# A change to a kernel

A Trainium2 kernel in raw Bass. Each change is traced through the code before it is run; then its result is given, and at the end why.

## The inputs

From the reference program:

~~~python
kernel_name = 'mk_seq_postln_d1_jaxref_r4_d61c99'
~~~

The reference program's inputs, by name, type and shape:

~~~text
L0_attn_x: float32 [8, 1024, 512]
L0_attn_wq: float32 [512, 512]
L0_attn_wk: float32 [512, 512]
L0_attn_wv: float32 [512, 512]
L0_attn_wout: float32 [512, 512]
L0_attn_lambda_q1: float32 [64]
L0_attn_lambda_q2: float32 [64]
L0_attn_lambda_k1: float32 [64]
L0_attn_lambda_k2: float32 [64]
L0_attn_subln_weight: float32 [128]
L0_ffn_gate_w: float32 [64, 512]
L0_ffn_w1: float32 [64, 352, 512]
L0_ffn_w2: float32 [64, 512, 352]
L0_ffn_w3: float32 [64, 352, 512]
L0_ffn_sw1: float32 [704, 512]
L0_ffn_sw2: float32 [512, 704]
L0_ffn_sw3: float32 [704, 512]
~~~

## The kernel

This version passes the check below. Parts that the changes do not touch are left out, as marked.

~~~python
from contextlib import ExitStack
import numpy as np
import concourse.bass as bass
from concourse import mybir
F32 = mybir.dt.float32
F32R = mybir.dt.float32r
BF16 = mybir.dt.bfloat16
I32 = mybir.dt.int32
U32 = mybir.dt.uint32
ALU = mybir.AluOpType
ACT = mybir.ActivationFunctionType
AX = mybir.AxisListType
P = 128
BATCH, SEQ, DIM = 8, 1024, 512
TOKENS = BATCH * SEQ
KD = DIM // P
HALF = 64
SUBS = DIM // HALF
HEADS = SUBS // 2
VD = 2 * HALF
FREQ = HALF // 2
GROUP = P // FREQ
LAMBDA_INIT = 0.8 - 0.6 * float(np.exp(-0.3 * 12))
SCALE = 1.0 / (128**-0.5)
EPS = 1e-5
EXPERTS, TOPK, CAP, INTER = 64, 6, 128, 352
SHARED = 704
CHUNK = 512
DMA = 16
class Stage:
    def __init__(self, nc, name):
        self.nc, self.name, self.stack = nc, name, ExitStack()
    def __enter__(self):
        return self
    def __exit__(self, *error):
        return self.stack.__exit__(*error)
    def sbuf(self, name, shape, dt=F32):
        return self.stack.enter_context(self.nc.sbuf_tensor(f"{self.name}_{name}", shape, dt))
    def psum(self, name, shape, dt=F32):
        return self.stack.enter_context(self.nc.psum_tensor(f"{self.name}_{name}", shape, dt))
    def sem(self, name):
        return self.stack.enter_context(self.nc.semaphore(f"{self.name}_{name}"))
def split_product(nc, out, lhs, rhs, first, last):
    nc.tensor.matmul(out, lhs[0], rhs[0], start=first, stop=False)
    nc.tensor.matmul(out, lhs[0], rhs[1], start=False, stop=False)
    return nc.tensor.matmul(out, lhs[1], rhs[0], start=False, stop=last)
def project(nc, x_t, w_qk, w_v, rope_plain, rope_cross, q_parts, k_parts, v_parts):
    x_view = x_t.rearrange("(k p) t -> p k t", p=P)
    with Stage(nc, "proj") as st:
# ... lines 50 to 83 left out
        PAIRS = 2 * SUBS // GROUP
        VT = CHUNK // P
        chunks = 2 * BATCH
        with nc.Block() as block:
# ... lines 88 to 152 left out
            def _(dve):
# ... lines 154 to 161 left out
                def qk_low(c, m):
                    dve.wait_ge(hi_done, PAIRS * c + m + 1)
                    nc.vector.tensor_tensor(out_lo[m % 2][:], turned[m % 2][:], out_hi[m % 2][:].bitcast(F32), ALU.subtract).then_inc(lo_done, 1)
                def v_low(c, m):
                    dve.wait_ge(v_hi_done, VT * c + m + 1)
                    nc.vector.tensor_tensor(v_out[m % 2][:, :, 1, :], ps_v[m % 2][:], v_out[m % 2][:, :, 0, :].bitcast(F32), ALU.subtract).then_inc(v_lo_done, 1)
                with dve.Fori(0, BATCH) as b:
                    for half in range(2):
# ... lines 170 to 172 left out
                        for m in range(PAIRS):
# ... lines 174 to 177 left out
                            for src, table, dst, sem in ((0, plain, by_real, real_done), (1, cross, by_imag, imag_done)):
                                nc.vector.tensor_tensor(
                                    dst[i][:],
                                    ps_qk[i][:, src : src + 1, :].to_broadcast([P, 2, CHUNK]),
                                    table[m // 2][:, :, cols],
                                    ALU.mult,
                                ).then_inc(sem if src == 0 else qk_read, 1)
                            dve.wait_ge(real_done, n + 1)
                            dve.wait_ge(qk_read, n + 3)
                            nc.vector.tensor_tensor(turned[i][:], by_real[i][:], by_imag[i][:], ALU.add).then_inc(turned_done, 1)
                            if m:
                                qk_low(c, m - 1)
# ... lines 190 to 220 left out
                                    (x_hi[half][:, k, toks], x_lo[half][:, k, toks]),
                                    (wv[0][:, k, :], wv[1][:, k, :]),
                                    k == 0, k == KD - 1)
                            last.then_inc(v_done, 1)
def attend(nc, q_parts, k_parts, v_parts, x, lambdas, subln, w_out, gate_t, ident_in, before_in, empty_slots, x1, x1_parts, total, slots):
    TILES = SEQ // P
    QT = 4
    QUADS = 2 * HEADS
    STEPS = QUADS * QT
    DIFF, TURN, LOW, VALUE, BACK, SQUARE, OUT, GATE, ROUTE, PLACE, SLOT = 1, 2, 3, 6, 9, 10, 24, 28, 30, 32, 34
    VALUE_TILES = [(0, 1, 2, 3), (4, 5, 6), (7,)]
    HALF_TILES = TILES // 2
    LOADS_QK = 8
    BIG = 1.0e6
    with Stage(nc, "att") as st:
        q_buf = [st.sbuf(f"q{i}", [P, 2, CHUNK], F32R) for i in range(2)]
        k_buf = [st.sbuf(f"k{i}", [P, 2, SEQ], F32R) for i in range(2)]
        v_buf = [st.sbuf(f"v{i}", [P, TILES, 2 * VD], F32R) for i in range(2)]
        prob = [[st.sbuf(f"prob{s}{i}", [P, SEQ]) for i in range(2)] for s in range(2)]
# ... lines 240 to 268 left out
        before = st.sbuf("before", [P, P], BF16)
        ones = st.sbuf("ones", [P, P], BF16)
        zeros = st.sbuf("zeros", [P, DIM])
        iota_i = st.sbuf("iota_i", [P, EXPERTS], I32)
        iota = st.sbuf("iota", [P, EXPERTS])
        token_i = st.sbuf("token_i", [P, 1], I32)
        token = st.sbuf("token", [P, 1])
# ... lines 276 to 280 left out
        x_in = [st.sbuf(f"x_in{i}", [P, DIM]) for i in range(2)]
        summed = st.sbuf("summed", [P, DIM])
        stats = st.sbuf("stats", [P, 6])
        mean_var = st.sbuf("mean_var", [P, 2])
        var_eps = st.sbuf("var_eps", [P, 1])
        neg_mean = st.sbuf("neg_mean", [P, 1])
# ... lines 287 to 294 left out
        top_val = st.sbuf("top_val", [P, 8])
        top_idx = st.sbuf("top_idx", [P, 8], U32)
        chosen = [st.sbuf(f"chosen{i}", [P, TOPK]) for i in range(2)]
        hit = st.sbuf("hit", [P, TOPK, EXPERTS])
# ... lines 299 to 303 left out
        hit_pos = st.sbuf("hit_pos", [P, TOPK, EXPERTS])
        pos_k = st.sbuf("pos_k", [P, TOPK])
# ... lines 306 to 315 left out
        POS = slice(P, P + EXPERTS)
        weights_in, lam_loaded, consts_in, pads_out = (st.sem(n) for n in ("weights_in", "lam_loaded", "consts_in", "pads_out"))
        held = st.sem("held")
# ... lines 319 to 332 left out
        y_done, sum_done, stats_done, mv_done = (st.sem(n) for n in ("y_done", "sum_done", "stats_done", "mv_done"))
        ln_step, ln_done, x1_done = st.sem("ln_step"), st.sem("ln_done"), st.sem("x1_done")
# ... lines 335 to 338 left out
        route_step, chosen_done, hit_step, mask_done = (st.sem(n) for n in ("route_step", "chosen_done", "hit_step", "mask_done"))
        pos_done, pos_read, seen_done, hit_pos_done, pos_k_done = (st.sem(n) for n in ("pos_done", "pos_read", "seen_done", "hit_pos_done", "pos_k_done"))
        slot_step, slot_done, token_done, entry_free = (st.sem(n) for n in ("slot_step", "slot_done", "token_done", "entry_free"))
        scattered = [st.sem(f"scattered{i}") for i in range(QT)]
        SETUP_POOL, SETUP_DVE = 6, 8
        ROUTE_STEPS, HIT_STEPS, SLOT_STEPS, RMS_STEPS, LN_STEPS = 4, 3, 4, 4, 3
        SCATTER = DMA * TOPK
        TILES_ALL = TOKENS // P
        def turns(mode):
            return range(SLOT - QT + 1 if mode == "last" else STEPS)
        def live(mode, jl, lag):
            return jl >= lag if mode == "first" else jl < lag if mode == "last" else True
        def quad(b, jl, lag):
            return QUADS * b + (jl - lag) // QT, (jl - lag) // QT % QUADS
        def tile(b, jl, lag):
            at = (jl - lag) // QT
            return TILES * b + at, at % TILES, TILES // 2 * b + at // 2
        def wait_past(eng, sem, value):
            if not isinstance(value, int) or value > 0:
                eng.wait_ge(sem, value)
        def load_qk(sp, b, q):
            th, h, i = q // HEADS, q % HEADS, q % 2
            own = slice(th * CHUNK, th * CHUNK + CHUNK)
            for s in range(2):
                src = slice((2 * h + s) * FREQ, (2 * h + s + 1) * FREQ)
                for ri in range(2):
                    at = s * HALF + ri * FREQ
                    sp.dma_start(q_buf[i][at : at + FREQ].bitcast(F32), q_parts[b, :, ri, src, own].rearrange("l f t -> f l t")).then_inc(qk_in[i], DMA)
                    sp.dma_start(k_buf[i][at : at + FREQ].bitcast(F32), k_parts[b, :, ri, src, :].rearrange("l f t -> f l t")).then_inc(qk_in[i], DMA)
        def load_v(sp, b, q):
            sp.dma_start(v_buf[q % 2][:].bitcast(F32), v_parts[b, q % HEADS].rearrange("(t p) c -> p t c", p=P)).then_inc(v_in[q % 2], DMA)
        def sp_turns(sp, b, mode):
            for jl in turns(mode):
# ... lines 372 to 388 left out
                if live(mode, jl, OUT):
                    n, k, pair = tile(b, jl, OUT)
                    if t == 0:
                        wait_past(sp, sum_done, n - 1)
                        sp.sem_inc(held, 1)
                        sp.dma_start(x_in[k % 2][:], x[bass.ds(n * P, P), :]).then_inc(x_loaded[k % 2], DMA)
# ... lines 395 to 399 left out
        def pe_turns(pe, b, mode):
            for jl in turns(mode):
# ... lines 402 to 434 left out
                if i < len(VALUE_TILES) and live(mode, jl, VALUE):
                    qn, q = quad(b, jl, VALUE)
                    if i == 0:
                        pe.wait_ge(hi_done, QT * (qn + 1))
                        pe.wait_ge(lo_done, QT * (qn + 1))
                        pe.wait_ge(lo2_done, QT * (qn + 1))
                        pe.wait_ge(v_in[q % 2], DMA * (QUADS // 2 * b + (jl - VALUE) // QT // 2 + 1))
                        wait_past(pe, raw_done, qn)
                    for c in VALUE_TILES[i]:
# ... lines 444 to 465 left out
        def pe_turn_heads(pe, b, jl):
            n, _, _ = tile(b, jl, OUT)
            pe.wait_ge(normed_done, n + 1)
            wait_past(pe, score_done, n)
            for h in range(HEADS):
                last = nc.tensor.transpose(ps_m[:, h * P : h * P + P], normed[:, h, :], ident[:])
            last.then_inc(at_done, 1)
        def pe_product(pe, b, jl):
            n, _, _ = tile(b, jl, OUT)
            pe.wait_ge(weight_step, 3)
            pe.wait_ge(at_lo_done, n + 1)
            for e in range(KD):
                last = split_product(nc, ps_m[:], (heads_t[0][:, e, :], heads_t[1][:, e, :]), (wo[0][:, e, :], wo[1][:, e, :]), e == 0, e == KD - 1)
            last.then_inc(y_done, 1)
        def pe_turn_x1(pe, b, jl):
            n, k, _ = tile(b, jl, OUT)
            pe.wait_ge(sum_done, n + 1)
            pe.wait_ge(x1_done, n + 1)
            for c in range(KD):
                last = nc.tensor.transpose(ps_m[:, c * P : c * P + P], x1_buf[k % 2][:, c * P : c * P + P], ident[:])
            last.then_inc(xt_done, 1)
# ... lines 487 to 502 left out
        def act_turns(act, b, mode):
            for jl in turns(mode):
# ... lines 505 to 511 left out
                if live(mode, jl, LOW):
                    _, q = quad(b, jl, LOW)
                    t = (jl - LOW) % QT
                    act.wait_ge(rest_done, STEPS * b + jl - LOW + 1)
                    nc.scalar.copy(diff_lo[q % 2][:, HALF_TILES:, t * P : t * P + P], ps_t[:, HALF_TILES:, :]).then_inc(lo2_done, 1)
                if mode == "first" and jl == QUADS:
# ... lines 518 to 520 left out
                if live(mode, jl, 0):
                    for s in range(2):
                        exp(act, b, jl, s)
                if piece == 0 and live(mode, jl, GATE):
                    act.wait_ge(lmax_done, n)
                    wait_past(act, route_step, ROUTE_STEPS * (n - 1))
                    nc.scalar.activation(score_exp[:], ps_m[:, 0:EXPERTS], ACT.Exp, bias=logit_max[:], accum_out=score_sum[:]).then_inc(score_done, 1)
                if piece == 3 and live(mode, jl, OUT):
                    act.wait_ge(xt_done, n + 1)
                    wait_past(act, gate_done, n)
                    wait_past(act, parts_stored, DMA * n)
                    nc.scalar.copy(x1_t[:, 0], ps_m[:].rearrange("p (h t) -> p h t", t=P)).then_inc(xt_hi_done, 1)
                if live(mode, jl, TURN):
                    qn, q = quad(b, jl, TURN)
                    t = (jl - TURN) % QT
                    act.wait_ge(t_done, STEPS * b + jl - TURN + 1)
                    wait_past(act, value_done, qn - 1)
                    nc.scalar.copy(diff_hi[q % 2][:, :, t * P : t * P + P], ps_t[:]).then_inc(hi_done, 1)
                if piece == BACK % QT and live(mode, jl, BACK):
                    _, q = quad(b, jl, BACK)
                    act.wait_ge(back_done, quad(b, jl, BACK)[0] + 1)
                    nc.scalar.copy(raw[:, q // HEADS, :, q % HEADS, :], ps_o[:].rearrange("p (t d) -> p t d", d=VD)).then_inc(raw_done, 1)
                if live(mode, jl, SQUARE):
                    qn, q = quad(b, jl, SQUARE)
                    h, par, t = q % HEADS, q // HEADS, (jl - SQUARE) % QT
                    act.wait_ge(raw_done, qn + 1)
                    wait_past(act, square_done, STEPS * b + jl - SQUARE)
                    nc.scalar.activation(square_junk[:], raw[:, par, t, h, :], ACT.Square, scale=VD**-0.5, accum_out=squares[:, par, t, h : h + 1]).then_inc(square_done, 1)
                if piece == 2 and live(mode, jl, OUT):
                    act.wait_ge(ln_done, n + 1)
                    wait_past(act, x1_stored[k % 2], 2 * DMA * pair)
                    wait_past(act, xt_done, n - 1)
                    nc.scalar.activation(x1_buf[k % 2][:], summed[:], ACT.Identity, bias=shift[:], scale=rstd[:]).then_inc(x1_done, 1)
                if piece == 0 and live(mode, jl, OUT):
                    act.wait_ge(at_done, n + 1)
                    wait_past(act, y_done, n)
                    nc.scalar.copy(heads_t[0][:], ps_m[:].rearrange("p (h t) -> p h t", t=P)).then_inc(at_hi_done, 1)
        def exp(act, b, jl, s):
            j, i = STEPS * b + jl, jl % 2
            act.wait_ge(max_done[s], j + 1)
            wait_past(act, diff_done, j - 1)
            if s == 0:
                q, t = jl // QT, jl % QT
                wait_past(act, normed_done, TILES * (b - 1) + QT * (q // HEADS) + t + 1)
                total = mass0[:, q // HEADS, t, q % HEADS : q % HEADS + 1]
            else:
                total = mass1[:, i : i + 1]
            nc.scalar.activation(prob[s][i][:], ps_s[s][:], ACT.Exp, bias=neg_max[:, s, i : i + 1], accum_out=total).then_inc(exp_done[s], 1)
        def dve_turns(dve, b, mode):
            for jl in turns(mode):
                piece = jl % QT
                n, k, pair = tile(b, jl, OUT)
                if live(mode, jl, LOW):
                    _, q = quad(b, jl, LOW)
                    t = (jl - LOW) % QT
                    own = (slice(None), slice(0, HALF_TILES), slice(t * P, t * P + P))
                    dve.wait_ge(hi_done, STEPS * b + jl - LOW + 1)
                    nc.vector.tensor_tensor(diff_lo[q % 2][own], ps_t[:, 0:HALF_TILES, :], diff_hi[q % 2][own].bitcast(F32), ALU.subtract).then_inc(lo_done, 1)
                if piece == 1 and live(mode, jl, OUT):
                    dve.wait_ge(at_hi_done, n + 1)
                    nc.vector.tensor_tensor(heads_t[1][:], ps_m[:].rearrange("p (h t) -> p h t", t=P), heads_t[0][:].bitcast(F32), ALU.subtract).then_inc(at_lo_done, 1)
                if live(mode, jl, DIFF):
                    i = (jl - DIFF) % 2
                    j = STEPS * b + jl - DIFF
                    q1, t1 = (jl - DIFF) // QT % QUADS, (jl - DIFF) % QT
                    dve.wait_ge(exp_done[1], j + 1)
                    nc.vector.reciprocal(mass1_inv[:, i : i + 1], mass1[:, i : i + 1]).then_inc(inv_done, 1)
                if piece == 2 and live(mode, jl, ROUTE):
                    dve_route(dve, b, jl, 0)
                if live(mode, jl, 0):
                    row_max(dve, b, jl, 0)
                if piece == 2 and live(mode, jl, ROUTE):
                    dve_route(dve, b, jl, 1)
                if live(mode, jl, 0):
                    row_max(dve, b, jl, 1)
                if piece == 0 and live(mode, jl, PLACE):
                    read_positions(dve, tile(b, jl, PLACE)[0], live(mode, jl, GATE))
                if piece == 0 and live(mode, jl, GATE):
                    dve.wait_ge(gate_done, n)
                    nc.vector.tensor_reduce(logit_max[:], ps_m[:, 0:EXPERTS], AX.X, ALU.max, negate=True).then_inc(lmax_done, 1)
                if live(mode, jl, DIFF):
                    dve.wait_ge(inv_done, j + 1)
                    nc.vector.scalar_tensor_tensor(weight2[:, i : i + 1], mass1_inv[:, i : i + 1], mass0[:, q1 // HEADS, t1, q1 % HEADS : q1 % HEADS + 1], neg_lam[:], ALU.mult, ALU.mult).then_inc(weight_done, 1)
                if piece == 2 and live(mode, jl, ROUTE):
                    dve_route(dve, b, jl, 2)
                if live(mode, jl, DIFF):
                    dve.wait_ge(weight_done, j + 1)
                    wait_past(dve, t_done, j - 1)
                    nc.vector.scalar_tensor_tensor(diff[i][:], prob[1][i][:], weight2[:, i : i + 1], prob[0][i][:], ALU.mult, ALU.add).then_inc(diff_done, 1)
                if piece == 1 and live(mode, jl, OUT):
                    dve.wait_ge(y_done, n + 1)
                    dve.wait_ge(x_loaded[k % 2], DMA * (pair + 1))
                    wait_past(dve, x1_done, n)
                    nc.vector.tensor_tensor(summed[:], ps_m[:], x_in[k % 2][:], ALU.add).then_inc(sum_done, 1)
                    dve.wait_ge(sum_done, n + 1)
                    nc.vector.bn_stats(stats[:], summed[:]).then_inc(stats_done, 1)
                    dve.wait_ge(stats_done, n + 1)
                    wait_past(dve, ln_done, n)
                    dve.sem_inc(held, 1)
                    nc.vector.bn_aggr(mean_var[:], stats[:]).then_inc(mv_done, 1)
                if piece == 2 and live(mode, jl, SLOT):
                    r = tile(b, jl, SLOT)[0]
                    dve.wait_ge(hit_pos_done, r + 1)
                    nc.vector.tensor_reduce(pos_k[:], hit_pos[:], AX.X, ALU.add).then_inc(pos_k_done, 1)
                if piece == 3 and live(mode, jl, OUT):
                    dve.wait_ge(xt_hi_done, n + 1)
                    nc.vector.tensor_tensor(x1_t[:, 1], ps_m[:].rearrange("p (h t) -> p h t", t=P), x1_t[:, 0].bitcast(F32), ALU.subtract).then_inc(xt_lo_done, 1)
        def dve_route(dve, b, jl, place):
            r, k, _ = tile(b, jl, ROUTE)
            done = ROUTE_STEPS * r
            if place == 0:
                dve.wait_ge(score_done, r + 1)
                nc.vector.reciprocal(score_inv[:], score_sum[:]).then_inc(route_step, 1)
                wait_past(dve, chosen_done, r)
                dve.sem_inc(held, 1)
                nc.vector.max(top_val[:], score_exp[:]).then_inc(route_step, 1)
            if place == 1:
                dve.wait_ge(route_step, done + 2)
                dve.sem_inc(held, 1)
                nc.vector.max_index(top_idx[:], top_val[:], score_exp[:]).then_inc(route_step, 1)
                dve.wait_ge(entry_free, r + 1)
                nc.vector.tensor_scalar(entry[k % QT][:, :, 1], top_val[:, 0:TOPK], score_inv[:], None, ALU.mult).then_inc(route_step, 1)
            if place == 2:
                dve.wait_ge(route_step, done + 3)
                wait_past(dve, hit_pos_done, r)
                nc.vector.tensor_tensor(
                    hit[:], iota[:].unsqueeze(1).to_broadcast([P, TOPK, EXPERTS]),
                    top_idx[:, 0:TOPK].unsqueeze(2).to_broadcast([P, TOPK, EXPERTS]), ALU.is_equal).then_inc(hit_step, 1)
        def read_positions(dve, n, gated):
            dve.wait_ge(pos_done, n + 1)
            if gated:
                dve.wait_ge(gate_done, n + 2)
            nc.vector.tensor_copy(pos[:], ps_m[:, POS]).then_inc(pos_read, 1)
            nc.vector.tensor_tensor(mask_seen[:], mask_seen[:], mask[:], ALU.add).then_inc(seen_done, 1)
        def row_max(dve, b, jl, s):
            i = jl % 2
            dve.wait_ge(s_done[s], STEPS * b + jl + 1)
            nc.vector.tensor_reduce(neg_max[:, s, i : i + 1], ps_s[s][:], AX.X, ALU.max, negate=True).then_inc(max_done[s], 1)
        def pool_norm(pool, n, par, t, j):
            pool.wait_ge(exp_done[0], j + 1)
            nc.gpsimd.tensor_tensor(mass_squared[:], mass0[:, par, t, :], mass0[:, par, t, :], ALU.mult).then_inc(rms_step, 1)
            pool.wait_ge(rms_step, RMS_STEPS * n + 1)
            nc.gpsimd.tensor_tensor(eps_mass[:], mass_squared[:], eps_col[:], ALU.mult).then_inc(rms_step, 1)
            pool.wait_ge(rms_step, RMS_STEPS * n + 2)
            pool.wait_ge(square_done, j + 1)
            nc.gpsimd.tensor_tensor(rms_sum[:], squares[:, par, t, :], eps_mass[:], ALU.add).then_inc(rms_step, 1)
            pool.wait_ge(rms_step, RMS_STEPS * n + 3)
            nc.gpsimd.tensor_tensor(rms[:], rms_sum[:], pow_col[:], ALU.pow).then_inc(rms_step, 1)
            pool.wait_ge(rms_step, RMS_STEPS * n + 4)
            wait_past(pool, at_done, n)
            nc.gpsimd.tensor_tensor(normed[:], raw[:, par, t, :, :], rms[:].unsqueeze(2).to_broadcast([P, HEADS, VD]), ALU.mult).then_inc(normed_done, 1)
        def pool_tiles(pool, b, final):
            for k in range(TILES):
                n = TILES * b + k
                early = n if isinstance(b, int) else TILES
                pool.wait_ge(mv_done, n + 1)
                wait_past(pool, x1_done, n)
                nc.gpsimd.tensor_tensor(var_eps[:], mean_var[:, 1:2], eps_col[:, 0:1], ALU.add).then_inc(ln_step, 1)
                nc.gpsimd.tensor_tensor(neg_mean[:], zeros[:, 0:1], mean_var[:, 0:1], ALU.subtract).then_inc(ln_step, 1)
                pool.wait_ge(ln_step, LN_STEPS * n + 2)
                nc.gpsimd.tensor_tensor(rstd[:], var_eps[:], pow_col[:, 0:1], ALU.pow).then_inc(ln_step, 1)
                pool.wait_ge(ln_step, LN_STEPS * n + 3)
                nc.gpsimd.tensor_tensor(shift[:], neg_mean[:], rstd[:], ALU.mult).then_inc(ln_done, 1)
                if early >= QT:
                    pool.wait_ge(scattered[k % QT], SCATTER * (2 * b + (k - QT) // QT + 1))
                    pool.sem_inc(entry_free, 1)
                if early >= 1:
                    pool_choose(pool, n - 1, (k - 1) % 2)
                if k < TILES - 1:
                    par, t = (k + 1) // QT, (k + 1) % QT
                    pool_norm(pool, n + 1, par, t, STEPS * b + QT * HEADS * par + QT * (HEADS - 1) + t)
                elif not final:
                    pool_norm(pool, n + 1, 0, 0, STEPS * (b + 1) + QT * (HEADS - 1))
                if early >= 2:
                    pool_scatter(pool, n - 2, k - 2)
                if early >= 1:
                    pool_hit_pos(pool, n - 1)
        def pool_hit_pos(pool, n):
            pool.wait_ge(pos_read, n + 1)
            pool.wait_ge(hit_step, HIT_STEPS * (n + 1))
            wait_past(pool, pos_k_done, n)
            nc.gpsimd.tensor_tensor(hit_pos[:], hit[:], pos[:].unsqueeze(1).to_broadcast([P, TOPK, EXPERTS]), ALU.mult).then_inc(hit_pos_done, 1)
        def pool_choose(pool, n, par):
            pool.wait_ge(route_step, ROUTE_STEPS * n + 3)
            pool.sem_inc(held, 1)
            nc.gpsimd.tensor_copy(chosen[par][:], top_idx[:, 0:TOPK]).then_inc(chosen_done, 1)
            pool.wait_ge(hit_step, HIT_STEPS * n + 1)
            nc.gpsimd.tensor_tensor(hit3[:], hit[:, 0 : TOPK // 2, :], hit[:, TOPK // 2 :, :], ALU.add).then_inc(hit_step, 1)
            pool.wait_ge(hit_step, HIT_STEPS * n + 2)
            nc.gpsimd.tensor_tensor(hit2[:], hit3[:, 0, :], hit3[:, 1, :], ALU.add).then_inc(hit_step, 1)
            pool.wait_ge(hit_step, HIT_STEPS * n + 3)
            pool.wait_ge(seen_done, n + 1)
            nc.gpsimd.tensor_tensor(mask[:], hit2[:], hit3[:, 2, :], ALU.add).then_inc(mask_done, 1)
        def pool_scatter(pool, n, at):
            par, four = at % 2, at % QT
            done = SLOT_STEPS * n
            pool.wait_ge(chosen_done, n + 1)
            pool.wait_ge(pos_k_done, n + 1)
            pool.sem_inc(held, 1)
            nc.gpsimd.tensor_scalar(over[:], pos_k[:], float(CAP), BIG, ALU.is_ge, ALU.mult).then_inc(slot_step, 1)
            nc.gpsimd.tensor_scalar(first_slot[:], chosen[par][:], float(CAP), None, ALU.mult).then_inc(slot_step, 1)
            nc.gpsimd.tensor_copy(entry[four][:, :, 0], token[:].to_broadcast([P, TOPK])).then_inc(token_done, 1)
            pool.wait_ge(slot_step, done + 2)
            nc.gpsimd.tensor_tensor(slot_f[:], first_slot[:], pos_k[:], ALU.add).then_inc(slot_step, 1)
            pool.wait_ge(token_done, 2 * n + 1)
            pool.sem_inc(held, 1)
            nc.gpsimd.tensor_scalar(token[:], token[:], float(P), None, ALU.add).then_inc(token_done, 1)
            pool.wait_ge(slot_step, done + 3)
            nc.gpsimd.tensor_tensor(slot_sum[:], slot_f[:], over[:], ALU.add).then_inc(slot_step, 1)
            pool.wait_ge(slot_step, done + 4)
            pool.sem_inc(held, 1)
            nc.gpsimd.tensor_copy(slot[four][:], slot_sum[:]).then_inc(slot_done, 1)
            pool.wait_ge(route_step, ROUTE_STEPS * (n + 1))
            pool.wait_ge(token_done, 2 * n + 2)
            pool.wait_ge(slot_done, n + 1)
            pool.sem_inc(held, 1)
            for c in range(TOPK):
                nc.gpsimd.indirect_dma_start(
                    slots, bass.IndirectOffsetOnAxis(ap=slot[four][:, c : c + 1], axis=0), entry[four][:, c, :], None,
                    bounds_check=EXPERTS * CAP - 1, oob_is_err=False,
                ).then_inc(scattered[four], DMA)
        with nc.Block() as block:
# ... lines 743 to 767 left out
            def _(pe):
                pe.wait_ge(consts_in, 2 * DMA)
                pe.wait_ge(before_done, 2)
                pe.wait_ge(setup_dve, SETUP_DVE)
                pe_turns(pe, 0, "first")
                with pe.Fori(1, BATCH) as b:
                    pe_turns(pe, b, "steady")
                pe_turns(pe, BATCH, "last")
            @block.scalar
            def _(act):
                act.wait_ge(setup_dve, 2)
                nc.scalar.activation(lam_exp[:], lam_sum[:], ACT.Exp).then_inc(setup_act, 1)
                act_turns(act, 0, "first")
                with act.Fori(1, BATCH) as b:
                    act_turns(act, b, "steady")
                act_turns(act, BATCH, "last")
            @block.vector
            def _(dve):
# ... lines 786 to 791 left out
                dve.wait_ge(setup_dve, 1)
                nc.vector.tensor_reduce(lam_sum[:], lam_prod[:], AX.X, ALU.add).then_inc(setup_dve, 1)
                nc.vector.memset(ones[:], 1.0).then_inc(setup_dve, 1)
                nc.vector.memset(mask_seen[:], 0.0).then_inc(setup_dve, 1)
                dve.wait_ge(setup_pool, SETUP_POOL)
                nc.vector.tensor_copy(iota[:], iota_i[:]).then_inc(setup_dve, 1)
                nc.vector.tensor_copy(token[:], token_i[:]).then_inc(setup_dve, 1)
                dve.wait_ge(setup_act, 1)
# ... lines 800 to 807 left out
            @block.gpsimd
            def _(pool):
                pool.sem_inc(entry_free, QT)
                nc.gpsimd.memset(zeros[:], 0.0).then_inc(setup_pool, 1)
                nc.gpsimd.memset(pow_col[:], -0.5).then_inc(setup_pool, 1)
                nc.gpsimd.memset(eps_col[:], EPS).then_inc(setup_pool, 1)
                nc.gpsimd.iota(iota_i[:], [[1, EXPERTS]], base=0, channel_multiplier=0).then_inc(setup_pool, 1)
                nc.gpsimd.iota(token_i[:], [[0, 1]], base=0, channel_multiplier=1).then_inc(setup_pool, 1)
                nc.gpsimd.memset(square_junk[:], 0.0).then_inc(setup_pool, 1)
                pool.wait_ge(setup_pool, SETUP_POOL)
                pool.wait_ge(pads_out, 3 * DMA)
                pool.wait_ge(weights_in, 3 * DMA)
                pool.wait_ge(setup_dve, SETUP_DVE)
                nc.gpsimd.tensor_tensor(wo_raw[:], wo_raw[:], subln_col[:].unsqueeze(2).to_broadcast([P, KD, DIM]), ALU.mult).then_inc(weight_step, 1)
                pool.wait_ge(setup_act, 3)
                nc.gpsimd.tensor_tensor(wo[1][:], wo_raw[:], wo[0][:].bitcast(F32), ALU.subtract).then_inc(weight_step, 1)
                nc.gpsimd.tensor_tensor(gate[1][:], gate_raw[:], gate[0][:].bitcast(F32), ALU.subtract).then_inc(weight_step, 1)
                pool_norm(pool, 0, 0, 0, QT * (HEADS - 1))
                pool_tiles(pool, 0, False)
                with pool.Fori(1, BATCH - 1) as b:
                    pool_tiles(pool, b, False)
                pool_tiles(pool, BATCH - 1, True)
                pool_choose(pool, TILES_ALL - 1, (TILES_ALL - 1) % 2)
                pool_scatter(pool, TILES_ALL - 2, TILES_ALL - 2)
                pool_hit_pos(pool, TILES_ALL - 1)
                pool_scatter(pool, TILES_ALL - 1, TILES_ALL - 1)
def experts(nc, x1, x1_parts, slots, w13_t, w2_t, sw13_t, sw2_t, ident_in, total):
    FULL = SHARED // P
    REST = SHARED - FULL * P
    UNITS = FULL + 1
    GROUPS = TOKENS // CHUNK
    PER = EXPERTS // GROUPS
    TT = CHUNK // P
    HT = -(-INTER // P)
    LAST = INTER - (HT - 1) * P
    assert REST == HALF
    with Stage(nc, "exp") as st:
# ... lines 845 to 870 left out
        const_in, table_in, shared_in = st.sem("const_in"), st.sem("table_in"), st.sem("shared_in")
        held = st.sem("held")
        split_hi, split_lo = st.sem("split_hi"), st.sem("split_lo")
        table_t, table_done = st.sem("table_t"), st.sem("table_done")
# ... lines 875 to 888 left out
        PLAN = [["0:", 0, 1], [2, 3, 4], [5, "z0", "z1"], ["z2", "z3:", "z3"]]
        def load_x(sp, g):
            sp.dma_start(
                x_t[:].rearrange("p t l c w -> p t (l c w)").bitcast(F32),
                x1_parts[bass.ds(g * TT, TT)].rearrange("t p w -> p t w")).then_inc(xt_in, DMA)
        def load_w13(sp, e):
            sp.dma_start(w13_raw[:], w13_t[e].rearrange("(k p) n -> p k n", p=P)).then_inc(w13_in, DMA)
        def load_w2(sp, e):
            sp.dma_start(w2_raw[:, 0 : HT - 1, :], w2_t[e, 0 : (HT - 1) * P, :].rearrange("(k p) n -> p k n", p=P)).then_inc(w2_in, DMA)
            sp.dma_start(w2_raw[0:LAST, HT - 1, :], w2_t[e, (HT - 1) * P : INTER, :]).then_inc(w2_in, DMA)
        def w13_high(act, e):
            act.wait_ge(w13_in, DMA * (e + 1))
            nc.scalar.copy(w13[0][:], w13_raw[:]).then_inc(w13_hi_done, 1)
        def w2_high(act, e):
            act.wait_ge(w2_in, 2 * DMA * (e + 1))
            nc.scalar.copy(w2[0][:, 0 : HT - 1, :], w2_raw[:, 0 : HT - 1, :])
            nc.scalar.copy(w2[0][0:LAST, HT - 1, :], w2_raw[0:LAST, HT - 1, :]).then_inc(w2_hi_done, 1)
        def w13_low(dve, e):
            dve.wait_ge(w13_hi_done, e + 1)
            nc.vector.tensor_tensor(w13[1][:], w13_raw[:], w13[0][:].bitcast(F32), ALU.subtract).then_inc(w13_lo_done, 1)
        def w2_low(dve, e):
            dve.wait_ge(w2_hi_done, e + 1)
            full, rest = (slice(0, P), slice(0, HT - 1)), (slice(0, LAST), HT - 1)
            nc.vector.tensor_tensor(w2[1][full], w2_raw[full], w2[0][full].bitcast(F32), ALU.subtract)
            nc.vector.tensor_tensor(w2[1][rest], w2_raw[rest], w2[0][rest].bitcast(F32), ALU.subtract).then_inc(w2_lo_done, 1)
# ... lines 914 to 1013 left out
        def act_unit(act, g, u):
            if isinstance(u, int):
                n = UNITS * g + u
                w = P if u < FULL else REST
                act.wait_ge(up_done, n + 1 + UNITS)
                act.wait_ge(hid_done, n + 1)
                nc.scalar.activation(silu[u % 2][0:w, :], ps_ab[u % 2][0:w, 0, :], ACT.Silu).then_inc(silu_done, 1)
                act.wait_ge(hid_done, n + 3)
                if u == 0:
                    act.wait_ge(z_done, TT * (g + 1))
                nc.scalar.copy(hid_hi[0:w, u, :], hid[u % 2][0:w, :]).then_inc(hid_hi_done, 1)
# ... lines 1025 to 1058 left out
        def pick(pool, e, r):
            i = r % 2
            nc.gpsimd.tensor_copy(rows[r][:], row_of[:, bass.ds(e, 1)]).then_inc(row_picked, 1)
            nc.gpsimd.tensor_copy(gates[i][:], gate_of[:, bass.ds(e, 1)]).then_inc(gate_picked, 1)
            pool.wait_ge(row_picked, e + 1)
            pool.wait_ge(xet_done, e)
            pool.sem_inc(held, 1)
            nc.gpsimd.indirect_dma_start(
                xe[i][:], None, x1, bass.IndirectOffsetOnAxis(ap=rows[r][:, 0:1], axis=0),
                bounds_check=TOKENS + CAP - 1, oob_is_err=False,
            ).then_inc(gathered[i], DMA)
        def z_tiles(r):
            return [int(u[1]) for u in PLAN[r] if isinstance(u, str) and u[0] == "z" and u[-1] != ":"]
        def pool_after(pool, g, r):
            pool.wait_ge(added, DMA * (PER * g + r + 1))
            pool.sem_inc(ye_free, 1)
            for t in z_tiles(r):
                pool.wait_ge(z_read, TT * g + t + 1 + TT)
                pool.sem_inc(held, 1)
                nc.gpsimd.dma_start(total[bass.ds(g * CHUNK + t * P, P), :], z_buf[t][:], accum_op=ALU.add).then_inc(z_added, DMA)
        def pool_z_free(pool, g, r):
            if z_tiles(r):
                pool.wait_ge(z_added, DMA * (TT * g + z_tiles(r)[-1] + 1))
                pool.sem_inc(z_free, len(z_tiles(r)))
# ... lines 1083 to 1144 left out
            def _(act):
                act.sem_inc(ye_done, 1)
                for i in range(2):
                    act.wait_ge(shared_in, (2 + 4 * i) * DMA)
                    nc.scalar.copy(sw13[0][:, :, i * SHARED : (i + 1) * SHARED], w13_raw[:]).then_inc(split_hi, 1)
                    nc.scalar.copy(sw2[0][:, 3 * i : 3 * i + 3, :], w2_raw[:]).then_inc(split_hi, 1)
                w13_high(act, 0)
                with act.Fori(0, GROUPS - 1) as g:
                    act_group(act, g, False)
                act_group(act, GROUPS - 1, True)
# ... lines 1155 to 1190 left out
def finish(nc, total, out):
    TT = 4
    GROUPS = TOKENS // (P * TT)
    BUFS = 4
    total_v, out_v = (t[0:TOKENS, :].rearrange("(g p t) d -> g p t d", p=P, t=TT) for t in (total, out))
    with Stage(nc, "fin") as st:
        a = [st.sbuf(f"a{i}", [P, TT, DIM]) for i in range(BUFS)]
        o = [st.sbuf(f"o{i}", [P, TT, DIM]) for i in range(BUFS)]
        stats = [st.sbuf(f"stats{i}", [P, TT, 6]) for i in range(BUFS)]
        mean_var = [st.sbuf(f"mean_var{i}", [P, TT, 2]) for i in range(BUFS)]
# ... lines 1201 to 1209 left out
        held = st.sem("held")
        stats_done, mv_done, const_done = st.sem("stats_done"), st.sem("mv_done"), st.sem("const_done")
        pool_step, ready, normed = st.sem("pool_step"), st.sem("ready"), st.sem("normed")
        with nc.Block() as block:
            @block.sync
            def _(sp):
                with sp.Fori(0, GROUPS // BUFS) as gg:
                    for i in range(BUFS):
                        g = BUFS * gg + i
                        sp.wait_ge(normed, g + 1)
                        sp.dma_start(a[i][:], total_v[g]).then_inc(loaded[i], DMA)
            @block.vector
            def _(dve):
                with dve.Fori(0, GROUPS // BUFS) as gg:
                    for i in range(BUFS):
                        g = BUFS * gg + i
                        dve.wait_ge(loaded[i], DMA * (gg + 1))
                        for t in range(TT):
                            last = nc.vector.bn_stats(stats[i][:, t, :], a[i][:, t, :])
                        last.then_inc(stats_done, 1)
                        dve.wait_ge(stats_done, g + 1)
                        dve.sem_inc(held, 1)
                        for t in range(TT):
                            last = nc.vector.bn_aggr(mean_var[i][:, t, :], stats[i][:, t, :])
                        last.then_inc(mv_done, 1)
            @block.gpsimd
            def _(pool):
# ... lines 1237 to 1240 left out
                with pool.Fori(0, GROUPS // BUFS) as gg:
                    for i in range(BUFS):
                        g = BUFS * gg + i
                        pool.wait_ge(mv_done, g + 1)
                        pool.wait_ge(normed, g + 1)
                        nc.gpsimd.tensor_tensor(var_eps[i][:], mean_var[i][:, :, 1], eps_col[:], ALU.add).then_inc(pool_step, 1)
                        nc.gpsimd.tensor_tensor(neg_mean[i][:], zeros[:], mean_var[i][:, :, 0], ALU.subtract).then_inc(pool_step, 1)
                        pool.wait_ge(pool_step, 3 * g + 2)
                        nc.gpsimd.tensor_tensor(rstd[i][:], var_eps[i][:], pow_col[:], ALU.pow).then_inc(pool_step, 1)
# ... lines 1250 to 1268 left out
def layer(nc, x, x_t, w_qk, w_v, w_out, lambdas, subln, gate_t, w13_t, w2_t, sw13_t, sw2_t, rope, ident, before, empty_slots, out):
    q_parts = nc.dram_tensor("q_parts", (BATCH, 2, 2, SUBS * FREQ, SEQ), F32).ap()
    k_parts = nc.dram_tensor("k_parts", (BATCH, 2, 2, SUBS * FREQ, SEQ), F32).ap()
    v_parts = nc.dram_tensor("v_parts", (BATCH, HEADS, SEQ, 2 * VD), F32).ap()
    x1 = nc.dram_tensor("x1", (TOKENS + CAP, DIM), F32).ap()
    x1_parts = nc.dram_tensor("x1_parts", (TOKENS // P, P, 2 * DIM), F32).ap()
    total = nc.dram_tensor("total", (TOKENS + CAP, DIM), F32).ap()
    slots = nc.dram_tensor("slots", (EXPERTS * CAP, 2), F32).ap()
    project(nc, x_t, w_qk, w_v, (rope[0], rope[2]), (rope[1], rope[3]), q_parts, k_parts, v_parts)
    attend(nc, q_parts, k_parts, v_parts, x, lambdas, subln, w_out, gate_t, ident, before, empty_slots, x1, x1_parts, total, slots)
    experts(nc, x1, x1_parts, slots, w13_t, w2_t, sw13_t, sw2_t, ident, total)
    finish(nc, total, out)
def shape_constants():
    inv = 1.0 / 10000.0 ** (np.arange(0, HALF, 2)[: HALF // 2].astype(np.float64) / HALF)
    angle = np.outer(np.arange(SEQ), inv)
    cos = np.tile(np.cos(angle).astype(np.float32).T, (GROUP, 1))
    sin = np.tile(np.sin(angle).astype(np.float32).T, (GROUP, 1))
    plain, cross = np.stack([cos, sin], 1), np.stack([-sin, cos], 1)
    rope = np.stack([plain * np.float32(SCALE), cross * np.float32(SCALE), plain, cross])
    ident = np.eye(P, dtype=np.float32)
    before = np.triu(np.ones((P, P), np.float32), 1)
    empty = np.zeros((EXPERTS * CAP, 2), np.float32)
    empty[:, 0] = TOKENS + np.tile(np.arange(CAP), EXPERTS)
    return {"rope": np.ascontiguousarray(rope), "ident": ident, "before": before, "empty_slots": empty}
def by_rotation(w):
    w = w.reshape(SUBS // GROUP, GROUP, FREQ, 2, DIM)
    return w.transpose(0, 3, 1, 2, 4).reshape(DIM, DIM).T
def kernel(**inputs):
# ... lines 1297 to 1319 left out
    for name, value in arrays.items():
        arrays[name] = value = np.ascontiguousarray(value)
        args[name] = nc.dram_tensor(f"in_{name}", value.shape, mybir.dt.from_np(value.dtype), kind="ExternalInput").ap()
    out = nc.dram_tensor("out", (TOKENS, DIM), F32, kind="ExternalOutput").ap()
# ... lines 1324 to 1327 left out
~~~

## The check

Each version is built for the chip and then run in the instruction-level simulator with its race detector on. The run must end, and the outputs must be finite and agree with the reference within bounds. A version can fail by a data race, a semaphore race, a deadlock, NaN or inf, wrong values, a read of memory that it has not written, or a refusal by the build. The simulator fills memory that was never written with NaN and refuses most reads of bytes that still belong to an earlier tile.

## Change 1, to the kernel above

~~~diff
--- before.py
+++ after.py
@@ -227,7 +227,7 @@
     QT = 4
     QUADS = 2 * HEADS
     STEPS = QUADS * QT
-    DIFF, TURN, LOW, VALUE, BACK, SQUARE, OUT, GATE, ROUTE, PLACE, SLOT = 1, 2, 3, 6, 9, 10, 24, 28, 30, 32, 34
+    DIFF, TURN, LOW, VALUE, BACK, SQUARE, OUT, GATE, ROUTE, HIT, PLACE, SLOT = 1, 2, 3, 6, 9, 10, 24, 28, 30, 31, 32, 36
     VALUE_TILES = [(0, 1, 2, 3), (4, 5, 6), (7,)]
     HALF_TILES = TILES // 2
     LOADS_QK = 8
@@ -585,14 +585,27 @@
                     q1, t1 = (jl - DIFF) // QT % QUADS, (jl - DIFF) % QT
                     dve.wait_ge(exp_done[1], j + 1)
                     nc.vector.reciprocal(mass1_inv[:, i : i + 1], mass1[:, i : i + 1]).then_inc(inv_done, 1)
+                if live(mode, jl, 0):
+                    row_max(dve, b, jl, 0)
+                    row_max(dve, b, jl, 1)
+                if piece == 2 and live(mode, jl, OUT):
+                    dve.wait_ge(sum_done, n + 1)
+                    nc.vector.bn_stats(stats[:], summed[:]).then_inc(stats_done, 1)
                 if piece == 2 and live(mode, jl, ROUTE):
                     dve_route(dve, b, jl, 0)
-                if live(mode, jl, 0):
-                    row_max(dve, b, jl, 0)
+                if piece == 2 and live(mode, jl, OUT):
+                    dve.wait_ge(stats_done, n + 1)
+                    wait_past(dve, ln_done, n)
+                    dve.sem_inc(held, 1)
+                    nc.vector.bn_aggr(mean_var[:], stats[:]).then_inc(mv_done, 1)
                 if piece == 2 and live(mode, jl, ROUTE):
                     dve_route(dve, b, jl, 1)
-                if live(mode, jl, 0):
-                    row_max(dve, b, jl, 1)
+                if piece == 3 and live(mode, jl, HIT):
+                    dve_hit(dve, b, jl)
+                if piece == 0 and live(mode, jl, SLOT):
+                    r = tile(b, jl, SLOT)[0]
+                    dve.wait_ge(hit_pos_done, r + 1)
+                    nc.vector.tensor_reduce(pos_k[:], hit_pos[:], AX.X, ALU.add).then_inc(pos_k_done, 1)
                 if piece == 0 and live(mode, jl, PLACE):
                     read_positions(dve, tile(b, jl, PLACE)[0], live(mode, jl, GATE))
                 if piece == 0 and live(mode, jl, GATE):
@@ -601,8 +614,6 @@
                 if live(mode, jl, DIFF):
                     dve.wait_ge(inv_done, j + 1)
                     nc.vector.scalar_tensor_tensor(weight2[:, i : i + 1], mass1_inv[:, i : i + 1], mass0[:, q1 // HEADS, t1, q1 % HEADS : q1 % HEADS + 1], neg_lam[:], ALU.mult, ALU.mult).then_inc(weight_done, 1)
-                if piece == 2 and live(mode, jl, ROUTE):
-                    dve_route(dve, b, jl, 2)
                 if live(mode, jl, DIFF):
                     dve.wait_ge(weight_done, j + 1)
                     wait_past(dve, t_done, j - 1)
@@ -612,16 +623,6 @@
                     dve.wait_ge(x_loaded[k % 2], DMA * (pair + 1))
                     wait_past(dve, x1_done, n)
                     nc.vector.tensor_tensor(summed[:], ps_m[:], x_in[k % 2][:], ALU.add).then_inc(sum_done, 1)
-                    dve.wait_ge(sum_done, n + 1)
-                    nc.vector.bn_stats(stats[:], summed[:]).then_inc(stats_done, 1)
-                    dve.wait_ge(stats_done, n + 1)
-                    wait_past(dve, ln_done, n)
-                    dve.sem_inc(held, 1)
-                    nc.vector.bn_aggr(mean_var[:], stats[:]).then_inc(mv_done, 1)
-                if piece == 2 and live(mode, jl, SLOT):
-                    r = tile(b, jl, SLOT)[0]
-                    dve.wait_ge(hit_pos_done, r + 1)
-                    nc.vector.tensor_reduce(pos_k[:], hit_pos[:], AX.X, ALU.add).then_inc(pos_k_done, 1)
                 if piece == 3 and live(mode, jl, OUT):
                     dve.wait_ge(xt_hi_done, n + 1)
                     nc.vector.tensor_tensor(x1_t[:, 1], ps_m[:].rearrange("p (h t) -> p h t", t=P), x1_t[:, 0].bitcast(F32), ALU.subtract).then_inc(xt_lo_done, 1)
@@ -640,12 +641,13 @@
                 nc.vector.max_index(top_idx[:], top_val[:], score_exp[:]).then_inc(route_step, 1)
                 dve.wait_ge(entry_free, r + 1)
                 nc.vector.tensor_scalar(entry[k % QT][:, :, 1], top_val[:, 0:TOPK], score_inv[:], None, ALU.mult).then_inc(route_step, 1)
-            if place == 2:
-                dve.wait_ge(route_step, done + 3)
-                wait_past(dve, hit_pos_done, r)
-                nc.vector.tensor_tensor(
-                    hit[:], iota[:].unsqueeze(1).to_broadcast([P, TOPK, EXPERTS]),
-                    top_idx[:, 0:TOPK].unsqueeze(2).to_broadcast([P, TOPK, EXPERTS]), ALU.is_equal).then_inc(hit_step, 1)
+        def dve_hit(dve, b, jl):
+            r, _, _ = tile(b, jl, HIT)
+            dve.wait_ge(route_step, ROUTE_STEPS * r + 3)
+            wait_past(dve, hit_pos_done, r)
+            nc.vector.tensor_tensor(
+                hit[:], iota[:].unsqueeze(1).to_broadcast([P, TOPK, EXPERTS]),
+                top_idx[:, 0:TOPK].unsqueeze(2).to_broadcast([P, TOPK, EXPERTS]), ALU.is_equal).then_inc(hit_step, 1)
         def read_positions(dve, n, gated):
             dve.wait_ge(pos_done, n + 1)
             if gated:
@@ -684,13 +686,13 @@
                 if early >= QT:
                     pool.wait_ge(scattered[k % QT], SCATTER * (2 * b + (k - QT) // QT + 1))
                     pool.sem_inc(entry_free, 1)
-                if early >= 1:
-                    pool_choose(pool, n - 1, (k - 1) % 2)
                 if k < TILES - 1:
                     par, t = (k + 1) // QT, (k + 1) % QT
                     pool_norm(pool, n + 1, par, t, STEPS * b + QT * HEADS * par + QT * (HEADS - 1) + t)
                 elif not final:
                     pool_norm(pool, n + 1, 0, 0, STEPS * (b + 1) + QT * (HEADS - 1))
+                if early >= 1:
+                    pool_choose(pool, n - 1, (k - 1) % 2)
                 if early >= 2:
                     pool_scatter(pool, n - 2, k - 2)
                 if early >= 1:
~~~

### Trace

1. The hunks, in order.
   - Constants: `HIT` = 31 is new, and `SLOT` goes from 34 to 36. `turns("last")` uses `SLOT`.
   - `dve_turns`: both `row_max` calls now precede route place 0. `bn_stats` and `bn_aggr` move from piece 1 to piece 2 (`summed`, `stats`, `mean_var`, `stats_done`, `mv_done`). `dve_hit` runs at piece 3. The `pos_k` reduce moves from piece 2 to piece 0, ahead of `read_positions`.
   - Route place 2 is removed, together with the old `bn_*` and `pos_k` blocks.
   - `dve_route` place 2 becomes `dve_hit`, with the same operands and waits and the `HIT` lag.
   - `pool_tiles`: `pool_norm(n + 1)` now precedes `pool_choose(n - 1)`.

2. Turn arithmetic. `HEADS` = 4, so `QUADS` = 8 and `STEPS` = 32. `turns("last")` was range(31) and is now range(33), jl 0 to 32. At jl = 32 in "last", live is 32 < lag, which holds only for SLOT = 36 among the lags. The DVE does one extra reduce there: (32 - 36)//4 = -1, r = 64 - 1 = 63, the last tile. The tail reaches the last tile as intended.

3. `bn_stats` at piece 2. For tile 0, `summed` is written at jl 25 and `bn_stats` runs at jl 26 behind `dve.wait_ge(sum_done, n + 1)`. Does the next `summed` overwrite it? That is at jl 29, behind `wait_past(dve, x1_done, n)` with n = 1. That x1 needs `ln_done`, which needs `mv_done`, which follows `stats_done`. The order closes. `mean_var` keeps its `ln_done` wait.

   ACT at jl 26 runs its exps before waiting for `ln_done`, and both `row_max` calls precede `bn_aggr`, so the pair has no visible cycle.

4. `dve_hit`. Tile r runs at global turn 31 + 4r. For r = 0 that is jl 31 in "first", live. In the steady trip b = 1, jl = 3 gives (3 - 31)//4 = -7, r = 1. In "last", jl = 27 gives -1, r = 63.

   It waits for `route_step` 4r + 3, which covers max, reciprocal and `max_index` of tile r. Could entry's `tensor_scalar` supply one of the three? It is issued after `max_index` on the DVE's strict FIFO, and needs `done + 2` ahead of it, as before the change. `hit` is guarded by `hit_pos_done` >= r, and Pool's choose of a tile precedes its `hit_pos`. Closed.

5. Pool reorder. Does `pool_norm(n + 1)` ahead of choose stall the chain? At k = 1, norm(2) needs `exp_done[0]` 15, `square_done` 15 and `at_done` 2. Tile 1's heads belong to OUT piece 0, jl 28, earlier than `mv_done` 2 at jl 30. At k = 3, norm(4) uses j = 28, whose square is at global turn 38, the same turn as tile 3's `bn_aggr`. ACT's SQUARE block comes before its piece-2 `ln_done` wait. choose(2) is wanted for tile 2's positions, read at turn 40. No cycle appears in the printed lines. The PE block for positions is left out of `pe_turns`, so its exact wait is not judged.

6. The `SLOT` block in the first trips. The line is `if piece == 0 and live(mode, jl, SLOT)`. In "first", live needs jl >= 36, and jl ends at 31, so none runs. In "steady", live returns True always.

   At b = 1, jl = 0: (0 - 36)//4 = -9, so r = 8 - 9 = -1. The old piece-2 value was (2 - 34)//4 = -8, r = 0. PLACE = 32 still gives -8, r = 0. So does the new lag pass one whole loop of 32 turns by an extra tile? It does: tile 0 belongs to global turn 36, b = 1, jl = 4, and jl = 0 yields a tile -1 that no condition suppresses.

7. What the spurious turn does. `dve.wait_ge(hit_pos_done, r + 1)` waits for 0 and passes. The `tensor_reduce` then reads all of `hit_pos`. Could it already be written?

   The writer is `pool_hit_pos`, first for n = 0, behind `pool.wait_ge(pos_read, 1)`. `pos_read` is incremented by `read_positions`, first called for tile 0 in this very turn (PLACE, jl = 0), and now after the `SLOT` block. DVE issues in FIFO order, so `hit_pos` cannot have been written by Pool on any schedule.

   Could setup have filled it? Pool's six setup writes all show: zeros, pow_col, eps_col, iota_i, token_i and square_junk. On the DVE a few setup lines are left out, but the passing code needed no fill of `hit_pos`, since its first read waited for `hit_pos_done` >= 1. No printed line writes it. The read is therefore of bytes never written under that name; they are NaN, or still bytes of the earlier stage's tensors.

8. Consequences if that read were let through. The reduce increments `pos_k_done` one time too many. `pool_scatter(0)` waits for `pos_k_done` >= 1, already met by tile -1, so `over` and `slot_f` may read `pos_k` unordered with the real reduce at jl = 4. `pool_hit_pos(n)` with `wait_past(pool, pos_k_done, n)` is likewise one reduce short and may overwrite `hit_pos` under its reader. NaN in `pos_k` could reach slot indices too. These come later than the read itself.

9. Weighing. The moved statistics, the hit and the Pool reorder close on printed waits. The spurious reduce at b = 1, jl = 0 is certain on every schedule and is met before the `pos_k` and `hit_pos` races it opens. The forecast is a failure by reading `hit_pos` before anything has written it. A report as NaN on the way is the near alternative, and a race on `pos_k` comes after that.

Verdict before the run: it reads memory that it has not written, or goes out of bounds (chance of passing: 4 in 100).

### Result

The version read memory that it had not written, or went out of bounds.

~~~text
RuntimeError: Attempt to read data for sbuf tensor att_hit_pos (id: 117) accessed memory that's uninitialized
~~~

## Trying a fix

Step 6 of the trace found it, with step 7 naming the read: `att_hit_pos` in the message is the input of the reduce for tile -1. Piece 0 with `SLOT` = 36 needs a 33-turn delay; piece 3 with lag 35 maps b = 1, jl = 3 to tile 0.

~~~diff
--- before.py
+++ after.py
@@ -228,5 +228,5 @@
     QUADS = 2 * HEADS
     STEPS = QUADS * QT
-    DIFF, TURN, LOW, VALUE, BACK, SQUARE, OUT, GATE, ROUTE, HIT, PLACE, SLOT = 1, 2, 3, 6, 9, 10, 24, 28, 30, 31, 32, 36
+    DIFF, TURN, LOW, VALUE, BACK, SQUARE, OUT, GATE, ROUTE, HIT, PLACE, SLOT = 1, 2, 3, 6, 9, 10, 24, 28, 30, 31, 32, 35
     VALUE_TILES = [(0, 1, 2, 3), (4, 5, 6), (7,)]
     HALF_TILES = TILES // 2
@@ -603,5 +603,5 @@
                 if piece == 3 and live(mode, jl, HIT):
                     dve_hit(dve, b, jl)
-                if piece == 0 and live(mode, jl, SLOT):
+                if piece == 3 and live(mode, jl, SLOT):
                     r = tile(b, jl, SLOT)[0]
                     dve.wait_ge(hit_pos_done, r + 1)
~~~

Tile r is reduced at turn 35 + 4r, from b = 1, jl = 3 to jl = 31 in "last", which is 64 reduces. `dve_hit` of tile r + 1, just ahead in that turn, already waits for `hit_pos_done` r + 1, so no new wait arises for r < 63. `read_positions` still follows the reduce. "last" shrinks to range(32), one turn above the passing kernel. The main risk is a hidden fault in the left-out `pe_turns` lines. Chance of passing: 87 in 100.

The patched version passed the check.

The pass confirms that 64 reduces, the first for tile 0, leave no unwritten read; the patched version was not run on a chip. It is a cure. It gives up the reduce's place at piece 0 and one turn of its lag, not the later reduce itself. The phrase "needs a 33-turn delay" is wrong: lag 36 puts tile 0 at turn 36, and "first" guards 32 turns, 0 to 31.

## Why change 1 failed

The check's rule decides: no read of SBUF bytes that nothing wrote. Before the change, lag 34 at piece 2 made the first steady reduce (2 - 34)//4 = -8, r = 0, so its wait was for 1 and held it behind Pool's first write. A chip would be exposed too (not run): the extra `pos_k_done` lets `pool_scatter` of a tile start before that tile's own reduce, so the slots may be stale.

The trace in hindsight. The forecast was right; steps 6 and 7 decided it and hold. Recounted, the failing version's reduces number 56 in "steady" and 9 in "last", 65 for 64 tiles, which agrees with one spurious reduce. Step 7 inferred that the left-out DVE setup lines do not fill `hit_pos`; the message confirms it.

Step 8's off-by-one races were not run; the patched version does not have them, since it issues one reduce per tile. Of the two, the overwrite of `hit_pos` under its reader is false: `pool_hit_pos(n)` also waits for `pos_read` n + 1, which `read_positions` gives after the reduce of tile n - 1 in the DVE's queue. Step 5 left the PE positions block in `pe_turns` open; the patched version, which keeps the Pool reorder, shows no deadlock there.

To carry over. When the lag or the piece of a software-pipelined block changes, the lag exceeds the guarded prologue, and the steady loop has no guard, evaluate the tile index at the first steady turn that runs the block: a tile of -1 makes its wait a wait for 0, and its increment shifts every later count by one.
